# A change to a kernel

A Trainium2 kernel in raw Bass. Each change is traced through the code before it is run; then its result is given, and at the end why.

## The inputs

The reference program's inputs, by name, type and shape:

~~~text
x: float32 [16, 128, 256]
ctx_2048: float32 [16, 128, 256]
g_xattn: float32 [2]
g_ffn: float32 [2]
L0_xattn_Wq: float32 [128, 128]
L0_xattn_bq: float32 [128]
L0_xattn_Wk: float32 [128, 128]
L0_xattn_bk: float32 [128]
L0_xattn_Wv: float32 [128, 128]
L0_xattn_bv: float32 [128]
L0_xattn_Wo: float32 [128, 128]
L0_xattn_bo: float32 [128]
L0_ffn_router_w: float32 [64, 256]
L0_ffn_gate_up_proj: float32 [64, 128, 256]
L0_ffn_down_proj: float32 [64, 256, 64]
L0_ffn_shared_gate_w: float32 [64, 256]
L0_ffn_shared_up_w: float32 [64, 256]
L0_ffn_shared_down_w: float32 [256, 64]
L0_ffn_shared_expert_gate_w: float32 [1, 256]
L1_xattn_Wi: float32 [768, 16]
L1_xattn_bi: float32 [16]
L1_xattn_Wf: float32 [768, 16]
L1_xattn_bf: float32 [16]
L1_xattn_ln_scale: float32 [256]
L1_ffn_wq: float32 [256, 2048]
L1_ffn_bq: float32 [2048]
L1_ffn_wk: float32 [256, 2048]
L1_ffn_bk: float32 [2048]
L1_ffn_wv: float32 [256, 2048]
L1_ffn_bv: float32 [2048]
L1_ffn_wo: float32 [2048, 256]
L1_ffn_bo: float32 [256]
L1_ffn_ln1_w: float32 [256]
L1_ffn_ln1_b: float32 [256]
L1_ffn_ln2_w: float32 [256]
L1_ffn_ln2_b: float32 [256]
L1_ffn_w_gate: float32 [256, 4]
L1_ffn_we1: float32 [4, 256, 256]
L1_ffn_be1: float32 [4, 256]
L1_ffn_we2: float32 [4, 256, 256]
L1_ffn_be2: float32 [4, 256]
~~~

## The kernel

This version passes the check below. Parts that the changes do not touch are left out, as marked.

~~~python
from collections import namedtuple
from contextlib import ExitStack
import numpy as np
import concourse.bass as bass
from concourse import mybir
F32 = mybir.dt.float32
BF16 = mybir.dt.bfloat16
F32R = mybir.dt.float32r
ALU = mybir.AluOpType
ACT = mybir.ActivationFunctionType
AX = mybir.AxisListType
P = 128
NB, S, D = 16, 128, 256
T = NB * S
DK = D // P
# ... lines 16 to 18 left out
NCHUNK = NB // CHUNK
DMA = 16
class Steps:
    def __init__(self, sem):
        self.sem, self.n = sem, 0
# ... lines 24 to 26 left out
class Kernel:
    def __init__(self, nc, io, stack):
        self.nc, self.io, self.stack, self.held, self.spare = nc, io, stack, [], []
        self.banks = [stack.enter_context(nc.psum_tensor(f"bank{i}", [P, BANK], F32)) for i in range(8)]
        self.act_steps, self.dve_steps, self.pool_steps = (Steps(self.sem(f"{n}_steps")) for n in ("act", "dve", "pool"))
    def sem(self, name):
        if self.spare:
            return self.spare.pop()
        self.held.append(self.stack.enter_context(self.nc.semaphore(name)))
        return self.held[-1]
    def sems(self, prefix, names):
        return namedtuple(prefix, names)(*(self.sem(f"{prefix}_{name}") for name in names.split()))
def tensors(k, stack, prefix):
    return lambda name, shape, dtype=F32: stack.enter_context(k.nc.sbuf_tensor(f"{prefix}_{name}", shape, dtype))
# ... lines 41 to 45 left out
HEADS, HD = 16, 8
POS = D
QPART = (0, 0, 0, 1, 1, 1, 2, 2, 2)
KPART = (0, 1, 2, 0, 1, 2, 0, 1, 2)
TERM_ROWS = len(QPART) * HD
MAX_ROWS = 3
ROWS = TERM_ROWS + MAX_ROWS
TILES = 4
GROUPS = HEADS // TILES
A_PAIRS = HEADS // 2
# ... lines 56 to 63 stand in the diff
    return m(
        sb("wqT", [P, P]), sb("wkT", [P, P]), sb("wvT", [P, P]), sb("woT", [P, P]), sb("bias", [P, 4]),
        sb("normed", [P, NB, D]), sb("vaug", [P, NB, 2, HEADS, HD + 1]),
        [sb(f"whole{i}", [P, 2, BANK]) for i in range(A_SLOTS)], [sb(f"parts{i}", [P, 2, 3, BANK], BF16) for i in range(A_SLOTS)],
        [sb(f"qs{i}", [ROWS, HEADS, POS], BF16) for i in range(A_RING)], [sb(f"ks{i}", [96, HEADS, POS], BF16) for i in range(A_RING)],
        [sb(f"negmax{i}", [P, HEADS, 2]) for i in range(2)], [sb(f"mrow{i}", [32, P]) for i in range(2)],
        [sb(f"mparts{i}", [32, 3, P], BF16) for i in range(2)], [sb(f"exp{i}", [P, 2, POS]) for i in range(A_EXPS)],
        [sb(f"inv{i}", [P, 2, TILES]) for i in range(2)], [sb(f"outq{i}", [P, 2, HEADS, HD]) for i in range(2)],
        [sb(f"sumT{i}", [P, POS]) for i in range(2)], [sb(f"outT{i}", [P, POS]) for i in range(2)], [sb(f"proj{i}", [P, POS]) for i in range(2)],
        [sb(f"stats{i}", [P, CHUNK, 6]) for i in range(NCHUNK)], [sb(f"mean_var{i}", [P, CHUNK, 2]) for i in range(NCHUNK)],
        [sb(f"rstd{i}", [P, CHUNK]) for i in range(NCHUNK)])
KEPT, KEPT_SLOTS, KEPT_EACH = 512, 4, 2
def kept_units(k):
    io, units = k.io, []
    for h in range(RH):
        units.append((io["b_wqk"][h], [k.qk_parts[h, i] for i in range(2)]))
    for g in range(RH // GROUP):
        for half in range(2):
            cols = slice(half * KEPT, (half + 1) * KEPT)
            units.append((io["b_wv"][g][:, cols], [k.v_parts[g, i][:, cols] for i in range(2)]))
    for h in range(0, RH, 2):
        units.append((io["b_wo"][h:h + 2].rearrange("h p n -> p h n"), [k.o_parts[h:h + 2, i].rearrange("h p n -> p h n") for i in range(2)]))
    return units
def kept_places(k, u, shape):
    first = (u % KEPT_SLOTS) * 2 * KEPT
    whole, high = (k.columns[:, :, :].rearrange("p k t -> p (k t)")[:, at:at + KEPT] for at in (first, first + KEPT))
    return [t if len(shape) == 2 else t.rearrange("p (h n) -> p h n", h=shape[1]) for t in (whole, high)]
# ... lines 91 to 126 stand in the diff
            sp.dma_start(flat(m.qs[r], 3 * t, 3), parts_of("q")[:, t:t + 1].broadcast_to([HD, 3, HEADS * POS])).then_inc(ring["stack_in"][r], DMA)
            sp.dma_start(flat(m.ks[r], 3 * t, 3), parts_of("k")).then_inc(ring["stack_in"][r], DMA)
    units = kept_units(k)
    def load_kept(u):
        r = u % KEPT_SLOTS
        if u >= KEPT_SLOTS:
            sp.wait_ge(ring["kept_out"][r], 2 * DMA * (u // KEPT_SLOTS))
        sp.dma_start(kept_places(k, u, units[u][0].shape)[0], units[u][0]).then_inc(ring["kept_in"][r], DMA)
    def store_kept(u):
        low, high = kept_places(k, u, units[u][0].shape)
        sp.wait_ge(s.kept_low, u + 1)
# ... lines 138 to 172 stand in the diff
    for r in range(KEPT_SLOTS):
# ... lines 174 to 204 stand in the diff
        last.then_inc(s.max_scores)
    def max_to_rows(b):
        pe.wait_ge(s.maxed, (b + 1) * HEADS)
        if b >= 3:
            pe.wait_ge(s.projected, b - 2)
# ... lines 210 to 221 stand in the diff
            pe.wait_ge(ring["max_in"][r], MAX_ROWS * DMA * (b // A_RING + 1))
# ... lines 223 to 229 stand in the diff
        last.then_inc(s.exp_scores)
    def times_v(b, g):
        bank, at = banks[4 + g % 2], b * GROUPS + g
        pe.wait_ge(s.exped, b * HEADS + TILES * (g + 1))
# ... lines 234 to 237 left out
        for kb in range(2):
            for tile in range(TILES):
                h = TILES * g + tile
                last = pe.matmul(bank[32 * tile:32 * tile + HD + 1, 0:POS], m.vaug[:, b, kb, h, :], m.expo[(b * HEADS + h) % A_EXPS][:, kb, :],
                                 start=kb == 0, stop=kb == 1)
        last.then_inc(s.weighted)
    def normalise(b, g):
        at = b * GROUPS + g
# ... lines 246 to 255 left out
            pe.wait_ge(s.projected, b)
        for qb in range(2):
            last = pe.transpose(banks[7][:, qb * P:(qb + 1) * P], m.outq[b % 2][:, qb, :, :].rearrange("p h d -> p (h d)"), k.ident[:, :])
        last.then_inc(s.out_sums)
# ... lines 260 to 274 stand in the diff
            normalise(*divmod((n - 3) // 2, GROUPS))
        if n >= 12 and (n - 12) % A_PAIRS == 0:
            to_features(n // A_PAIRS - 1)
        if n >= 13 and (n - 13) % A_PAIRS == 0:
# ... lines 279 to 309 stand in the diff
        if b >= 2:
# ... lines 311 to 320 stand in the diff
        if at >= A_EXPS:
            act.wait_ge(s.weighted, (at - A_EXPS) // TILES + 1)
        act.activation(m.expo[at % A_EXPS][:, :, :].rearrange("p k q -> p (k q)"), banks[2 + h % 2][:, :], ACT.Exp,
                       scale=float(1 / np.sqrt(np.float32(P)))).then_inc(s.exped)
    def times_v(b, g):
        at = b * GROUPS + g
        act.wait_ge(s.weighted, at + 1)
# ... lines 328 to 341 stand in the diff
            b = n // A_PAIRS - 1
            act.wait_ge(s.out_sums, b + 1)
            act.activation(m.outT[b % 2][:, :], banks[7][:, 0:POS], ACT.Identity, bias=m.bias[:, 2:3]).then_inc(s.out_turned)
        if n >= 13 and (n - 13) % A_PAIRS == 0:
            b = n // A_PAIRS - 1
            act.wait_ge(s.proj_sums, b + 1)
            if b >= 2:
                act.wait_ge(s.added, b - 1)
            act.activation(m.proj[b % 2][:, :], banks[7][:, 0:POS], ACT.Identity, bias=m.bias[:, 3:4]).then_inc(s.projected)
def layer0_dve(k, m, s, ring):
# ... lines 352 to 358 stand in the diff
            dve.bn_stats(stats[:, b, :], k.resid[:, chunk * CHUNK + b, :]).then_inc(own.tick())
        dve.wait_ge(own.sem, own.n)
        for b in range(CHUNK):
# ... lines 362 to 367 stand in the diff
        for b in range(CHUNK):
# ... lines 369 to 400 stand in the diff
        view = banks[6][:, 0:2 * P].rearrange("p (q h d) -> p q h d", q=2, h=TILES)
        dve.wait_ge(s.turned_back, at + 1)
        dve.reciprocal(m.inv[g % 2][:, :, :], view[:, :, :, HD]).then_inc(own.tick())
        dve.wait_ge(own.sem, own.n)
        if g == 0 and b >= 2:
# ... lines 406 to 420 stand in the diff
            b = n // A_PAIRS - 1
            dve.wait_ge(s.projected, b + 1)
            dve.scalar_tensor_tensor(k.resid[:, b, :], m.proj[b % 2][:, :], k.gates[:, 0:1], k.resid[:, b, :], ALU.mult, ALU.add).then_inc(s.added)
def layer0_pool(k, m, s, ring):
    pool, own = k.nc.gpsimd, k.pool_steps
    pool.memset(k.ident[:, :], 0.0).then_inc(own.tick())
    pool.wait_ge(own.sem, own.n)
# ... lines 428 to 443 stand in the diff
        pool.wait_ge(own.sem, own.n)
        pool.tensor_copy(m.mparts[i][:, 1, :], m.mrow[i][:, :]).then_inc(own.tick())
        pool.wait_ge(own.sem, own.n)
        pool.tensor_tensor(m.mparts[i][:, 2, :], m.mrow[i][:, :], m.mparts[i][:, 1, :], ALU.subtract).then_inc(s.max_split)
        for u in kept_of(b):
            whole, high = kept_places(k, u, (P, KEPT))
            pool.wait_ge(ring["kept_in"][u % KEPT_SLOTS], DMA * (u // KEPT_SLOTS + 1))
# ... lines 451 to 456 stand in the diff
        layer0_sp(k, m, s, ring)
        layer0_pe(k, m, s, ring)
        layer0_act(k, m, s, ring)
# ... lines 460 to 466 left out
HALF = NCHUNK // 2
# ... lines 468 to 478 left out
TURN = {turn: i + 1 for i, turn in enumerate(TURNS)}
# ... lines 480 to 506 left out
def experts_semaphores(k):
    s = k.sems("e", "router_in var root normed turned columns logit_sums logits x_hi x_lo peaked exps comb comb_turned comb_copied "
# ... lines 509 to 515 left out
def experts_sp(k, m, s, ring, before, finished):
    sp, io = k.nc.sync, k.io
# ... lines 518 to 545 left out
    for dst, src in ((k.gate_w[:, :, :], io["m_gate_w"]), (k.gate_bias[:, :], io["m_gate_bias"]), (k.head_mask[:, :], io["m_head_mask"])):
        sp.dma_start(dst, src).then_inc(k.small_in, DMA)
    sp.dma_start(k.ctxT[:, :, :], io["m_ctxT"].rearrange("(k p) t -> p k t", p=P)).then_inc(k.ctxT_in, DMA)
    for chunk in range(HALF):
# ... lines 550 to 553 left out
    for sem in finished:
        sp.sem_clear(sem)
    for n in range(len(E_STEPS) + E_LAG):
        for chunk in range(HALF, NCHUNK):
# ... lines 558 to 564 left out
def experts_pe(k, m, s, ring, before):
    pe, banks = k.nc.tensor, k.banks
# ... lines 567 to 571 left out
    def route(chunk, piece, bank):
        t = m.routers[chunk % HALF]
        if piece == 3:
            pe.wait_ge(s.normed, chunk + 1)
            turn(t.norm.rows, 0, bank).then_inc(s.turned)
        if piece == 4:
            turn(t.norm.rows, 1, bank).then_inc(s.turned)
# ... lines 579 to 594 left out
        u, chunk = E_STEPS[n]
# ... lines 596 to 614 left out
        u, chunk = E_STEPS[n]
# ... lines 616 to 626 left out
        for chunk in range(HALF):
# ... lines 628 to 637 left out
        bank, used = banks[2 * (n % 2) + 1], None
        for chunk in range(NCHUNK):
# ... lines 640 to 654 left out
def experts_act(k, m, s, ring, before):
    act, banks, own = k.nc.scalar, k.banks, k.act_steps
    def route(chunk, piece, bank):
        t, cols = m.routers[chunk % HALF], slice(chunk * BANK, (chunk + 1) * BANK)
        if piece == 1:
            act.wait_ge(s.var, chunk + 1)
            act.activation(t.norm.rstd[:, :], t.norm.rstd[:, :], ACT.Sqrt).then_inc(s.root)
# ... lines 662 to 666 left out
        if piece == 5:
            act.wait_ge(s.logit_sums, chunk + 1)
            act.copy(t.logits[:, :, :], bank[:, 0:CHUNK * (EXPERTS + 1)].rearrange("p (b n) -> p b n", b=CHUNK)).then_inc(s.logits)
            act.copy(m.x_split[0][:, :, cols], k.columns[:, :, cols]).then_inc(s.x_hi)
# ... lines 671 to 674 left out
        if piece == 11:
            act.wait_ge(s.comb_turned, chunk + 1)
            act.copy(m.combT[:, cols], bank[0:EXPERTS + 1, :]).then_inc(s.comb_copied)
    def split_weights(u):
# ... lines 679 to 682 left out
        if E_UNITS[u][1] < PAIRS:
            act.copy(m.split[i][0][:, :], m.raw[r][:, :]).then_inc(s.weights_hi)
        else:
            act.copy(m.split[i][0][:, 0:GU // 2], m.raw[r][:, 0:GU // 2])
            act.copy(m.split[i][0][0:WIDTH, GU:], m.raw[r][0:WIDTH, GU:]).then_inc(s.weights_hi)
    act.wait_ge(before.added, NB)
    for piece in range(ROUTE_PIECES):
        for chunk in range(HALF):
# ... lines 691 to 695 left out
    for n in range(len(E_STEPS) + E_LAG):
        bank = banks[2 * (n % 2) + 1]
        for chunk in range(NCHUNK):
# ... lines 699 to 701 left out
            if piece == 1:
                act.wait_ge(s.column_var, chunk + 1)
                act.activation(m.columns_norm.rstd[:, :], m.columns_norm.rstd[:, :], ACT.Sqrt).then_inc(s.column_root)
# ... lines 705 to 709 left out
        if 1 <= n <= len(E_STEPS):
# ... lines 711 to 714 left out
            act.copy(m.hidden_split[at % E_HIDDEN][0][0:rows, :], m.hidden[at % 2][0:rows, :]).then_inc(s.hidden_hi)
# ... lines 716 to 724 left out
def experts_dve(k, m, s, ring, before):
    dve, banks, own = k.nc.vector, k.banks, k.dve_steps
    def norm_start(t, src, var):
        for b in range(CHUNK):
            dve.bn_stats(t.stats[:, b, :], src[:, b, :]).then_inc(own.tick())
        dve.wait_ge(own.sem, own.n)
        for b in range(CHUNK):
            dve.bn_aggr(t.mean_var[:, b, :], t.stats[:, b, :]).then_inc(own.tick())
        dve.wait_ge(own.sem, own.n)
        dve.tensor_scalar(t.rstd[:, :], t.mean_var[:, :, 1], EPS_LN, None, ALU.add).then_inc(var)
    def norm_end(t, src):
        dve.reciprocal(t.rstd[:, :], t.rstd[:, :]).then_inc(own.tick())
        dve.wait_ge(own.sem, own.n)
        for b in range(CHUNK):
            last = dve.tensor_scalar(t.rows[:, b, :], src[:, b, :], t.mean_var[:, b, 0:1], t.rstd[:, b:b + 1], ALU.subtract, ALU.mult)
        return last
    def route(chunk, piece):
        t, src = m.routers[chunk % HALF], k.resid[:, chunk * CHUNK:(chunk + 1) * CHUNK, :]
# ... lines 743 to 746 left out
        if piece == 2:
            dve.wait_ge(s.root, chunk + 1)
            if chunk >= HALF:
                dve.wait_ge(s.turned, NCHUNK)
            norm_end(t.norm, src).then_inc(s.normed)
        if piece == 6:
            dve.wait_ge(s.logits, chunk + 1)
            dve.tensor_reduce(t.peak[:, :], routed, AX.X, ALU.max).then_inc(own.tick())
            dve.wait_ge(own.sem, own.n)
            dve.tensor_tensor(probs[:, :, :], routed, wide(t.peak), ALU.subtract).then_inc(s.peaked)
        if piece == 8:
            dve.wait_ge(s.exps, chunk + 1)
            dve.tensor_reduce(t.total[:, :], probs[:, :, :], AX.X, ALU.add).then_inc(own.tick())
# ... lines 760 to 770 left out
        if piece == 10:
            dve.tensor_reduce(t.weight[:, :], best[:, :, :], AX.X, ALU.add).then_inc(own.tick())
# ... lines 773 to 782 left out
    def split_weights(u):
        r, i = u % E_RING, u % E_SPLITS
        dve.wait_ge(s.weights_hi, u + 1)
        if E_UNITS[u][1] < PAIRS:
            dve.tensor_tensor(m.split[i][1][:, :], m.raw[r][:, :], m.split[i][0][:, :].bitcast(F32), ALU.subtract).then_inc(s.weights_lo)
        else:
            dve.tensor_tensor(m.split[i][1][:, 0:GU // 2], m.raw[r][:, 0:GU // 2], m.split[i][0][:, 0:GU // 2].bitcast(F32), ALU.subtract)
            dve.tensor_tensor(m.split[i][1][0:WIDTH, GU:], m.raw[r][0:WIDTH, GU:], m.split[i][0][0:WIDTH, GU:].bitcast(F32),
                              ALU.subtract).then_inc(s.weights_lo)
    dve.wait_ge(before.added, NB)
    for piece in range(ROUTE_PIECES):
        for chunk in range(HALF):
# ... lines 795 to 797 left out
    for n in range(len(E_STEPS) + E_LAG):
        for chunk in range(NCHUNK):
            if route_piece(chunk, n) is not None:
                route(chunk, route_piece(chunk, n))
            piece, src = column_piece(chunk, n), k.resid[:, chunk * CHUNK:(chunk + 1) * CHUNK, :]
# ... lines 803 to 805 left out
            if piece == 2:
# ... lines 807 to 809 left out
                norm_end(m.columns_norm, src).then_inc(s.column_rows)
        if n == NB:
            dve.wait_ge(k.small_in, 3 * DMA)
            for par in range(2):
                dve.tensor_reduce(k.parity[:, par:par + 1], k.head_mask[:, :].rearrange("p (r e) -> p e r", e=2)[:, par, :], AX.X, ALU.add).then_inc(k.parity_ready)
        if n < NB:
            heads = k.ctx[:, n, :].rearrange("p (h d) -> p h d", h=CELLS)
            dve.tensor_reduce(m.head_mean[:, n, :], heads, AX.X, ALU.add).then_inc(own.tick())
# ... lines 818 to 820 left out
            dve.tensor_tensor(heads, heads, m.head_mean[:, n, :].unsqueeze(2).to_broadcast([P, CELLS, CD]), ALU.subtract).then_inc(s.centred)
        if 1 <= n <= len(E_STEPS):
# ... lines 823 to 825 left out
            dve.tensor_tensor(lo[0:rows, :], m.hidden[at % 2][0:rows, :], hi[0:rows, :].bitcast(F32), ALU.subtract).then_inc(s.hidden_lo)
# ... lines 827 to 833 left out
        if n >= E_LAG:
            u, chunk = E_STEPS[n - E_LAG]
            half, pair = E_UNITS[u]
            if pair == PAIRS:
                dve.wait_ge(s.out_sums, n - E_LAG + 1)
                for bank in (4 + 2 * chunk, 5 + 2 * chunk):
                    b = half * NB // 2 + 2 * (bank - 4)
                    dve.scalar_tensor_tensor(k.resid[:, b:b + 2, :], banks[bank][:, :].rearrange("p (b n) -> p b n", b=2), k.gates[:, 1:2],
                                             k.resid[:, b:b + 2, :], ALU.mult, ALU.add).then_inc(s.added)
        if n < len(E_STEPS) and E_STEPS[n][1] == 0 and E_STEPS[n][0] + 1 < len(E_UNITS):
            split_weights(E_STEPS[n][0] + 1)
def experts_pool(k, m, s, ring, before):
    pool = k.nc.gpsimd
    def rest_of_x(chunk):
        cols = slice(chunk * BANK, (chunk + 1) * BANK)
        pool.wait_ge(s.x_hi, chunk + 1)
        pool.tensor_tensor(m.x_split[1][:, :, cols], k.columns[:, :, cols], m.x_split[0][:, :, cols].bitcast(F32), ALU.subtract).then_inc(s.x_lo)
    pool.wait_ge(before.added, NB)
    for chunk in range(HALF):
        rest_of_x(chunk)
    for n in range(len(E_STEPS)):
        for chunk in range(HALF, NCHUNK):
# ... lines 856 to 858 left out
        (u, chunk), i, rows = E_STEPS[n], n % 2, expert_rows(n)
# ... lines 860 to 867 left out
        m, (s, ring) = experts_memory(k, stack), experts_semaphores(k)
# ... lines 869 to 874 left out
CELLS, CD = 16, 16
# ... lines 876 to 908 left out
    pe, banks = k.nc.tensor, k.banks
# ... lines 910 to 922 left out
    pool, own = k.nc.gpsimd, k.pool_steps
# ... lines 924 to 941 left out
    sp, io = k.nc.sync, k.io
# ... lines 943 to 945 left out
    pe, banks = k.nc.tensor, k.banks
    pe.wait_ge(before.added, 2 * NCHUNK)
    for half in range(2):
        for i, chunk in enumerate(LEFT):
# ... lines 950 to 959 left out
    for which, bank, done in ((1, 4, s.f_sums), (0, 5, s.i_sums)):
# ... lines 961 to 966 left out
    act, banks, own = k.nc.scalar, k.banks, k.act_steps
# ... lines 968 to 971 left out
    for i, chunk in enumerate(LEFT):
# ... lines 973 to 975 left out
        for i, chunk in enumerate(LEFT):
# ... lines 977 to 995 left out
def scan_dve(k, m, w, s, before):
    dve, banks, own = k.nc.vector, k.banks, k.dve_steps
    dve.wait_ge(before.added, 2 * NCHUNK)
    for chunk in LEFT:
        t, src = w.norms[chunk], k.resid[:, chunk * CHUNK:(chunk + 1) * CHUNK, :]
# ... lines 1001 to 1007 left out
    for i, chunk in enumerate(LEFT):
        t, src = w.norms[chunk], k.resid[:, chunk * CHUNK:(chunk + 1) * CHUNK, :]
# ... lines 1010 to 1048 left out
    pool, own = k.nc.gpsimd, k.pool_steps
# ... lines 1050 to 1058 left out
def cells_sp(k, m, w, s, peak_in, gates_in, finished):
    sp = k.nc.sync
    def gates(n):
# ... lines 1062 to 1085 left out
    pe, banks = k.nc.tensor, k.banks
# ... lines 1087 to 1148 left out
    act, banks, own = k.nc.scalar, k.banks, k.act_steps
# ... lines 1150 to 1182 left out
def cells_dve(k, m, w, s):
    dve, banks, own = k.nc.vector, k.banks, k.dve_steps
    for n in range(NB + M_LATER - 1):
# ... lines 1186 to 1214 left out
        if g >= 0 and piece == 2:
# ... lines 1216 to 1222 left out
            resid = k.resid[:, group, :].rearrange("p b (h d) -> p b h d", h=CELLS)
# ... lines 1224 to 1237 left out
        m, (s, peak_in, gates_in) = mlstm_memory(k, stack), mlstm_semaphores(k)
# ... lines 1239 to 1253 left out
RH, RD = 16, 128
# ... lines 1255 to 1266 left out
    at = n - RH * (chunk - 1)
    return at if chunk and 0 <= at < INPUT_PIECES else None
def gate_piece(chunk, n):
    at = n - RH * (chunk + 1) - 5
# ... lines 1271 to 1301 left out
    sp, io = k.nc.sync, k.io
    sp.wait_ge(before.done, NCHUNK)
    for dst, src in ((m.vectors[:, :], io["b_vectors"]), (m.head_bias[:, :, :], io["b_head_bias"]), (m.swap_bias[:, :, :], io["b_swap_bias"]),
                     (m.bo[:, :], io["b_bo"].broadcast_to([P, D]))):
# ... lines 1306 to 1332 left out
        for kind, chunk, piece in pieces(n):
# ... lines 1334 to 1367 left out
def gate_act(k, m, s, chunk, piece, bank):
# ... lines 1369 to 1372 left out
    if piece in (3, 4):
# ... lines 1374 to 1377 left out
        for d in range(DK):
            last = act.activation(m.columns[:, d, half * 2 * P:(half + 1) * 2 * P], bank[:, 2 * d * P:2 * (d + 1) * P], ACT.Identity,
                                  bias=m.vectors[:, 6 + d:7 + d], scale=m.vectors[:, 4 + d:5 + d])
# ... lines 1381 to 1394 left out
    dve, own = k.nc.vector, k.dve_steps
# ... lines 1396 to 1449 left out
    dve, own = k.nc.vector, k.dve_steps
# ... lines 1451 to 1458 left out
    dve, own = k.nc.vector, k.dve_steps
# ... lines 1460 to 1462 left out
        last = dve.tensor_scalar(dst[:, b, :], src[:, b, :], t.mean_var[:, b, 0:1], t.rstd[:, b:b + 1], ALU.subtract, ALU.mult)
    return last
def attention_pe(k, m, w, s, ring, before):
    pe, banks = k.nc.tensor, k.banks
# ... lines 1467 to 1480 left out
        chunk, _ = divmod(n, RH)
        pe.wait_ge(s.x_lo, chunk + 1)
        pe.wait_ge(ring["qk_in"][n % 2], 2 * DMA * (n // 2 + 1))
        for which, bank in ((0, Q), (1, K)):
# ... lines 1485 to 1506 left out
        chunk, _ = divmod(group, RH // GROUP)
# ... lines 1508 to 1533 left out
    def project(n):
        chunk, h = divmod(n, RH)
        i = n % 2
        pe.wait_ge(s.out_lo, n + 1)
        pe.wait_ge(ring["o_in"][n % 2], 2 * DMA * (n // 2 + 1))
        if h == 0 and chunk:
            pe.wait_ge(s.y_added, 2 * chunk)
        for b in range(CHUNK):
            last = product(pe, banks[OUT + b // 2][:, (b % 2) * D:(b % 2 + 1) * D], [t[:, b * S:(b + 1) * S] for t in w.outT[i]], [t[:, :] for t in w.split_o[i]],
                           h == 0 and b % 2 == 0, h == RH - 1)
        last.then_inc(s.proj_sums)
# ... lines 1545 to 1558 left out
        for kind, chunk, piece in pieces(n):
# ... lines 1560 to 1565 left out
def attention_act(k, m, w, s, ring, before):
    act, banks, own = k.nc.scalar, k.banks, k.act_steps
    def input_chunk(chunk, piece):
# ... lines 1569 to 1572 left out
        if piece in (6, 7):
# ... lines 1574 to 1577 left out
            for d in range(DK):
                last = act.activation(w.columns[:, d, half * 2 * P:(half + 1) * 2 * P], banks[V][:, 2 * d * P:2 * (d + 1) * P], ACT.Identity,
                                      bias=m.vectors[:, 2 + d:3 + d], scale=m.vectors[:, d:d + 1])
# ... lines 1581 to 1584 left out
    def exponentials(n):
        i = n % 2
        act.wait_ge(s.peaked, n + 1)
        if n >= 2:
            act.wait_ge(s.inverted, n - 1)
        if n >= 3:
            act.wait_ge(s.probs_turned, n - 2)
        for b in range(CHUNK):
            last = act.activation(w.probs[n % 3][:, b, :], banks[SC][:, b * S:(b + 1) * S], ACT.Exp, bias=w.peak[i][:, b:b + 1],
                                  accum_out=w.total[i][:, b:b + 1])
        last.then_inc(s.exps)
    def queries_keys(n):
        h, i, half = n % RH, n % 2, P // 2
        for which, bank in ((0, Q), (1, K)):
# ... lines 1599 to 1601 left out
            for dst, src in ((0, half), (half, 0)):
                last = act.activation(w.turned[i][dst:dst + half, which, :], banks[bank][src:src + half, :], ACT.Identity,
                                      bias=m.swap_bias[dst:dst + half, which, h:h + 1])
# ... lines 1605 to 1631 left out
        for kind, chunk, piece in pieces(n):
# ... lines 1633 to 1637 left out
    dve, banks, own = k.nc.vector, k.banks, k.dve_steps
# ... lines 1639 to 1659 left out
        for which, bank in ((0, Q), (1, K)):
# ... lines 1661 to 1704 left out
        for kind, chunk, piece in pieces(n):
# ... lines 1706 to 1717 left out
    pool, own = k.nc.gpsimd, k.pool_steps
# ... lines 1719 to 1744 left out
        for kind, chunk, piece in pieces(n):
# ... lines 1746 to 1761 left out
    sp, io = k.nc.sync, k.io
# ... lines 1763 to 1768 left out
    for chunk in range(LATE):
# ... lines 1770 to 1772 left out
    for chunk in range(NCHUNK):
# ... lines 1774 to 1779 left out
    pe, banks = k.nc.tensor, k.banks
    def up(n):
        (chunk, e, mb), i = MOE_STEPS[n], n % 2
# ... lines 1783 to 1791 left out
        (chunk, e, mb), base = MOE_STEPS[n], 4 + 2 * (MOE_STEPS[n][0] % 2)
# ... lines 1793 to 1815 left out
    act, banks = k.nc.scalar, k.banks
# ... lines 1817 to 1838 left out
    dve, banks = k.nc.vector, k.banks
# ... lines 1840 to 1876 left out
        m, (s, ring) = block_memory(k, stack), block_semaphores(k)
# ... lines 1878 to 1896 left out
def program(nc, io):
    with ExitStack() as stack:
        k = Kernel(nc, io, stack)
        k.resid, k.columns = (stack.enter_context(nc.sbuf_tensor(n, s, F32)) for n, s in (("resid", [P, NB, D]), ("columns", [P, DK, T])))
        k.ident, k.gates = (stack.enter_context(nc.sbuf_tensor(n, s, F32)) for n, s in (("ident", [P, P]), ("gates", [P, 4])))
        k.columns_ready = [k.sem(f"columns_ready{chunk}") for chunk in range(NCHUNK)]
        k.gates_ready, k.ident_ready = (k.sem(n) for n in ("gates_ready", "ident_ready"))
# ... lines 1904 to 1907 left out
        with ExitStack() as context:
            k.ctx = context.enter_context(nc.sbuf_tensor("ctx", [P, NB, D], F32))
            own = len(k.held)
            k.x_in, k.ctx_in = ([k.sem(f"{name}{chunk}") for chunk in range(NCHUNK)] for name in ("x_in", "ctx_in"))
            k.gates_in = k.sem("gates_in")
# ... lines 1913 to 1920 left out
def layouts(a):
    from_name = lambda n: np.asarray(a[n])
    out = {"x": from_name("x"), "ctx": from_name("ctx_2048")}
    gates = np.concatenate([from_name("g_xattn")[:, None], from_name("g_ffn")[:, None]], 1).reshape(4)
    out["gates"] = np.broadcast_to(gates, (P, 4))
    turned = lambda t: t.reshape((HEADS, HD) + t.shape[1:]).swapaxes(0, 1).reshape(t.shape)
    for n in "qkvo":
        wT = from_name(f"L0_xattn_W{n}")
# ... lines 1929 to 1955 left out
    qk = np.stack([from_name("L1_ffn_wq"), from_name("L1_ffn_wk")]).reshape(2, DK, P, RH, RD)
# ... lines 1957 to 1982 left out
    arrays, io = layouts(inputs), {}
    for n, v in arrays.items():
        io[n] = nc.dram_tensor("in_" + n, v.shape, mybir.dt.from_np(v.dtype), kind="ExternalInput").ap()
    io["out"] = nc.dram_tensor("out", (NB, S, D), F32, kind="ExternalOutput").ap()
    for n, (shape, dtype) in SCRATCH.items():
        io[n] = nc.dram_tensor(n, shape, dtype).ap()
    program(nc, io)
    return _run(nc, [{"in_" + n: v for n, v in arrays.items()}], core_ids=[0]).results[0]["out"]
~~~

## The check

Each version is built for the chip and then run in the instruction-level simulator with its race detector on. The run must end, and the outputs must be finite and agree with the reference within bounds. A version can fail by a data race, a semaphore race, a deadlock, NaN or inf, wrong values, a read of memory that it has not written, or a refusal by the build. The simulator fills memory that was never written with NaN and refuses most reads of bytes that still belong to an earlier tile.

## Change 1, to the kernel above

~~~diff
--- before.py
+++ after.py
@@ -56,8 +56,29 @@
 A_SLOTS = 3
 A_RING = 4
 A_EXPS = 8
-AHEAD = HEADS + 3 * HEADS // 4
-A_STEPS = NB * A_PAIRS + 6
+FIRST = 2
+LEAD = A_PAIRS + 3 * A_PAIRS // 4
+A_LAST = NB * A_PAIRS
+A_STEPS = A_LAST + LEAD + 6
+Q_AT, K_AT, V_AT = 0, 3, 6
+def pair_at(t, after):
+    i, at = divmod(t - after + A_PAIRS, 2 * A_PAIRS)
+    return i + 1 if at == 0 and FIRST <= i + 1 < NB // 2 else None
+def score_uses():
+    uses = []
+    for t in range(A_LAST):
+        uses += [("max", 2 * t), ("max", 2 * t + 1)]
+        for kind, after in (("q", Q_AT), ("k", K_AT), ("v", V_AT)):
+            if pair_at(t, after) is not None:
+                uses.append((kind, pair_at(t, after)))
+    return uses
+USES = score_uses()
+USE = {use: i for i, use in enumerate(USES)}
+def score_bank(kind, i):
+    return USE[kind, i] % 2 if (kind, i) in USE else "qkv".index(kind) + 4 * i
+def turned_at(t):
+    b, at = divmod(t - A_PAIRS, A_PAIRS)
+    return b if at == 0 and 0 <= b < NB else None
 def layer0_memory(k, stack):
     sb = tensors(k, stack, "a")
     m = namedtuple("m", "wqT wkT wvT woT bias normed vaug whole parts qs ks negmax mrow mparts expo inv outq sumT outT proj stats mean_var rstd")
@@ -91,36 +112,31 @@
 def kept_of(b):
     return range(KEPT_EACH * b, min(KEPT_EACH * (b + 1), 2 * RH))
 def layer0_semaphores(k):
-    s = k.sems("a", "weights_in var root normed qk_sums v_sums qk_whole qk_rounded q_rest k_rest q_middle k_middle q_low k_low v_copied k_ones "
+    s = k.sems("a", "weights_in var root normed qk_sums v_sums qk_whole qk_rounded q_rest k_rest q_middle k_middle q_low k_low v_copied first_ones k_ones "
                "max_scores maxed max_turned max_copied max_split exp_scores exped cleared weighted sums_copied turned_back divided "
                "out_sums out_turned proj_sums projected added kept_high kept_low")
     return s, {n: [k.sem(f"a_{n}{i}") for i in range(count)] for n, count in (("q_out", A_SLOTS), ("k_out", A_SLOTS), ("stack_in", A_RING), ("max_in", A_RING), ("kept_in", KEPT_SLOTS), ("kept_out", KEPT_SLOTS))}
 def layer0_sp(k, m, s, ring):
     sp, io = k.nc.sync, k.io
-    def load_inputs(chunk):
+    def load(dst, src, chunk, landed):
         b = slice(chunk * CHUNK, (chunk + 1) * CHUNK)
-        sp.dma_start(k.resid[:, b, :], io["x"][b, :, :].rearrange("b p n -> p b n")).then_inc(k.x_in[chunk], DMA)
-        sp.dma_start(k.ctx[:, b, :], io["ctx"][b, :, :].rearrange("b p n -> p b n")).then_inc(k.ctx_in[chunk], DMA)
-    load_inputs(0)
-    sp.dma_start(k.gates[:, :], io["gates"]).then_inc(k.gates_in, DMA)
-    for dst, name in ((m.wqT, "a_wqT"), (m.wkT, "a_wkT"), (m.wvT, "a_wvT"), (m.woT, "a_woT"), (m.bias, "a_bias")):
-        sp.dma_start(dst[:, :], io[name]).then_inc(s.weights_in, DMA)
-    for chunk in range(1, NCHUNK):
-        load_inputs(chunk)
-    def store_parts(i):
-        for n, (name, ready) in enumerate((("q", s.q_low), ("k", s.k_low))):
-            sp.wait_ge(ready, i + 1)
-            for j in range(2):
-                sp.dma_start(io[f"a_{name}_parts"][2 * i + j].rearrange("t p n -> p t n"),
-                             m.parts[i % A_SLOTS][:, n, :, j * POS:(j + 1) * POS]).then_inc(ring[f"{name}_out"][i % A_SLOTS], DMA)
+        sp.dma_start(dst[:, b, :], src[b, :, :].rearrange("b p n -> p b n")).then_inc(landed[chunk], DMA)
+    def store_parts(i, name):
+        n = "qk".index(name)
+        sp.wait_ge(s.k_low if n else s.q_low, i + 1)
+        for j in range(2):
+            sp.dma_start(io[f"a_{name}_parts"][2 * i + j].rearrange("t p n -> p t n"),
+                         m.parts[i % A_SLOTS][:, n, :, j * POS:(j + 1) * POS]).then_inc(ring[f"{name}_out"][i % A_SLOTS], DMA)
     def stack(b):
         r, i = b % A_RING, b // 2
         flat = lambda t, first, count: t[first * HD:(first + count) * HD, :, :].rearrange("p h n -> p (h n)")
         parts_of = lambda n: io[f"a_{n}_parts"][b].rearrange("t (d h) n -> d t (h n)", d=HD)
         sp.wait_ge(ring["q_out"][i % A_SLOTS], 2 * DMA * (i // A_SLOTS + 1))
         sp.wait_ge(ring["k_out"][i % A_SLOTS], 2 * DMA * (i // A_SLOTS + 1))
-        if b < A_RING:
-            sp.wait_ge(s.k_ones, b + 1)
+        if b == 0:
+            sp.wait_ge(s.first_ones, 1)
+        elif b < A_RING:
+            sp.wait_ge(s.k_ones, b)
         else:
             sp.wait_ge(s.exp_scores, (b - A_RING + 1) * HEADS)
         for t in range(3):
@@ -138,35 +154,48 @@
         for dst, src in zip(units[u][1], (high, low)):
             sp.dma_start(dst, src).then_inc(ring["kept_out"][u % KEPT_SLOTS], DMA)
     def kept(b):
-        if b:
-            for u in kept_of(b - 1):
-                store_kept(u)
-            for u in kept_of(b + 1):
-                load_kept(u)
+        for u in kept_of(b - 1):
+            store_kept(u)
+        for u in kept_of(b + 1):
+            load_kept(u)
     def max_rows(b):
         sp.wait_ge(s.max_split, b + 1)
         for part in range(MAX_ROWS):
             row = TERM_ROWS + part
             sp.dma_start(m.qs[b % A_RING][row:row + 1, :, :].rearrange("o h (q n) -> o (h q) n", q=2),
                          m.mparts[b % 2][:, part, :]).then_inc(ring["max_in"][b % A_RING], DMA)
-        kept(b)
-    for i in range(1, NB // 2 + 1):
-        store_parts(i - 1)
-        if i == 3:
+    load(k.resid, io["x"], 0, k.x_in)
+    load(k.ctx, io["ctx"], 0, k.ctx_in)
+    for dst, name in ((m.wqT, "a_wqT"), (m.wkT, "a_wkT"), (m.wvT, "a_wvT"), (m.bias, "a_bias"), (m.woT, "a_woT")):
+        sp.dma_start(dst[:, :], io[name]).then_inc(s.weights_in, DMA)
+    sp.dma_start(k.gates[:, :], io["gates"]).then_inc(k.gates_in, DMA)
+    for chunk in range(1, NCHUNK):
+        load(k.resid, io["x"], chunk, k.x_in)
+    for i in range(FIRST):
+        for name in "qk":
+            store_parts(i, name)
+        if i == 0:
             stack(0)
-    for b in range(1, A_RING):
-        stack(b)
-    for u in range(KEPT_SLOTS):
-        load_kept(u)
-    for i in range(AHEAD):
-        if i >= 2 and (i - 2) % HEADS == HEADS - 1:
-            max_rows((i - 2) // HEADS)
-    for n in range(A_STEPS):
-        for h in range(2):
-            i = 2 * n + h + AHEAD - 2
-            if i % HEADS == HEADS - 1 and i // HEADS < NB:
-                max_rows(i // HEADS)
-        if n % A_PAIRS == A_PAIRS - 1 and n // A_PAIRS + A_RING < NB:
+            stack(1)
+            load(k.ctx, io["ctx"], 1, k.ctx_in)
+    for t in range(A_STEPS):
+        b = turned_at(t)
+        if b is not None:
+            max_rows(b)
+            if b == 0:
+                for later in range(2, A_RING):
+                    stack(later)
+                for u in range(KEPT_SLOTS):
+                    load_kept(u)
+            else:
+                kept(b)
+            if b < NCHUNK - 2:
+                load(k.ctx, io["ctx"], b + 2, k.ctx_in)
+        for name, after in (("q", 6), ("k", 9)):
+            if pair_at(t, after) is not None:
+                store_parts(pair_at(t, after), name)
+        n = t - LEAD
+        if n >= 0 and n % A_PAIRS == A_PAIRS - 1 and n // A_PAIRS + A_RING < NB:
             stack(n // A_PAIRS + A_RING)
     for u in kept_of(NB - 1):
         store_kept(u)
@@ -174,31 +203,39 @@
         sp.wait_ge(ring["kept_out"][r], 2 * DMA * (2 * RH // KEPT_SLOTS))
 def layer0_pe(k, m, s, ring):
     pe, banks = k.nc.tensor, k.banks
-    pe.wait_ge(s.weights_in, 5 * DMA)
-    for i in range(NB // 2):
-        for n, (wT, src) in enumerate(((m.wqT, m.normed), (m.wkT, k.ctx))):
-            if n == 0:
-                pe.wait_ge(s.normed, i // 2 + 1)
+    def freed(use):
+        at = USE[use] - 2
+        if at < 0:
+            pe.wait_ge(s.qk_rounded, 2)
+        else:
+            kind, i = USES[at]
+            if kind == "max":
+                pe.wait_ge(s.maxed, i + 1)
+            elif kind == "v":
+                pe.wait_ge(s.v_copied, i + 1)
             else:
-                pe.wait_ge(k.ctx_in[i // 2], DMA)
-            if i >= 2:
-                pe.wait_ge(s.qk_rounded, 2 * (i - 2) + n + 1)
-            pe.matmul(banks[n + 4 * (i % 2)][:, :], wT[:, :], src[:, 2 * i:2 * i + 2, :].rearrange("p b n -> p (b n)"),
-                      start=True, stop=True).then_inc(s.qk_sums)
-        if i >= 2:
-            pe.wait_ge(s.v_copied, i - 1)
-        for j in range(4):
-            b, kb = 2 * i + j // 2, j % 2
-            last = pe.matmul(banks[2 + 4 * (i % 2)][:, j * P:(j + 1) * P], k.ctx[:, b, kb * P:(kb + 1) * P], m.wvT[:, :], start=True, stop=True)
-        last.then_inc(s.v_sums)
-    def score_max(b, h):
-        bank, r, at = banks[h % 2], b % A_RING, b * HEADS + h
+                pe.wait_ge(s.qk_rounded, 2 * i + (1 if kind == "q" else 2))
+    def project(kind, i):
+        bank = banks[score_bank(kind, i)]
+        if i >= FIRST:
+            freed((kind, i))
+        if kind == "q":
+            pe.wait_ge(s.normed, i // 2 + 1)
+            pe.matmul(bank[:, :], m.wqT[:, :], m.normed[:, 2 * i:2 * i + 2, :].rearrange("p b n -> p (b n)"), start=True, stop=True).then_inc(s.qk_sums)
+        if kind == "k":
+            pe.wait_ge(k.ctx_in[i // 2], DMA)
+            pe.matmul(bank[:, :], m.wkT[:, :], k.ctx[:, 2 * i:2 * i + 2, :].rearrange("p b n -> p (b n)"), start=True, stop=True).then_inc(s.qk_sums)
+        if kind == "v":
+            for j in range(4):
+                b, kb = 2 * i + j // 2, j % 2
+                last = pe.matmul(bank[:, j * P:(j + 1) * P], k.ctx[:, b, kb * P:(kb + 1) * P], m.wvT[:, :], start=True, stop=True)
+            last.then_inc(s.v_sums)
+    def score_max(i):
+        b, h = divmod(i, HEADS)
+        bank, r = banks[score_bank("max", i)], b % A_RING
         if h == 0:
             pe.wait_ge(ring["stack_in"][r], 6 * DMA * (b // A_RING + 1))
-        if at >= 2:
-            pe.wait_ge(s.maxed, at - 1)
-        else:
-            pe.wait_ge(s.qk_rounded, NB)
+        freed(("max", i))
         for qb in range(2):
             last = pe.matmul(bank[:, qb * POS:(qb + 1) * POS], m.qs[r][0:TERM_ROWS, h, qb * P:(qb + 1) * P], m.ks[r][0:TERM_ROWS, h, :],
                              start=True, stop=True)
@@ -210,12 +247,6 @@
         elif b:
             pe.wait_ge(s.max_copied, b)
         pe.transpose(banks[7][0:32, 0:P], m.negmax[b % 2][:, :, :].rearrange("p h q -> p (h q)"), k.ident[:, :]).then_inc(s.max_turned)
-    def maxima(i):
-        if i < NB * HEADS:
-            score_max(*divmod(i, HEADS))
-        b, h = divmod(i - 2, HEADS)
-        if h == HEADS - 1 and 0 <= b < NB:
-            max_to_rows(b)
     def exponentials(b, h):
         bank, r, at = banks[2 + h % 2], b % A_RING, b * HEADS + h
         if h == 0:
@@ -223,7 +254,7 @@
         if at >= 2:
             pe.wait_ge(s.exped, at - 1)
         else:
-            pe.wait_ge(s.v_copied, NB // 2)
+            pe.wait_ge(s.v_copied, FIRST)
         for kb in range(2):
             last = pe.matmul(bank[:, kb * POS:(kb + 1) * POS], m.ks[r][0:ROWS, h, kb * P:(kb + 1) * P], m.qs[r][0:ROWS, h, :],
                              start=True, stop=True)
@@ -260,15 +291,23 @@
     def residual(b):
         pe.wait_ge(s.out_turned, b + 1)
         pe.matmul(banks[7][:, 0:POS], m.woT[:, :], m.outT[b % 2][:, :], start=True, stop=True).then_inc(s.proj_sums)
+    pe.wait_ge(s.weights_in, 5 * DMA)
+    for i in range(FIRST):
+        for kind in "qkv":
+            project(kind, i)
     pe.wait_ge(k.ident_ready, 1)
-    for i in range(AHEAD):
-        maxima(i)
-    for n in range(A_STEPS):
-        b, j = divmod(n, A_PAIRS)
-        for h in (2 * j, 2 * j + 1):
-            maxima(b * HEADS + h + AHEAD)
-            if b < NB:
-                exponentials(b, h)
+    for t in range(A_STEPS):
+        n = t - LEAD
+        for side in range(2):
+            if t < A_LAST:
+                score_max(2 * t + side)
+            if side and turned_at(t) is not None:
+                max_to_rows(turned_at(t))
+            if 0 <= n < A_LAST:
+                exponentials(*divmod(2 * n + side, HEADS))
+        for kind, after in (("q", Q_AT), ("k", K_AT), ("v", V_AT)):
+            if t < A_LAST and pair_at(t, after) is not None:
+                project(kind, pair_at(t, after))
         if n % 2 == 0 and 2 <= n < NB * A_PAIRS + 2:
             times_v(*divmod((n - 2) // 2, GROUPS))
         if n % 2 == 1 and 3 <= n < NB * A_PAIRS + 3:
@@ -279,31 +318,39 @@
             residual(n // A_PAIRS - 1)
 def layer0_act(k, m, s, ring):
     act, banks = k.nc.scalar, k.banks
-    act.wait_ge(k.gates_in, DMA)
-    act.activation(k.gates[:, :], k.gates[:, :], ACT.Tanh).then_inc(k.gates_ready)
     def root(chunk):
         act.wait_ge(s.var, chunk + 1)
         act.activation(m.rstd[chunk][:, :], m.rstd[chunk][:, :], ACT.Sqrt).then_inc(s.root)
+    def rounded(kind, i):
+        n, r = "qk".index(kind), i % A_SLOTS
+        bank = banks[score_bank(kind, i)]
+        act.wait_ge(s.qk_sums, 2 * i + n + 1)
+        if i >= A_SLOTS:
+            act.wait_ge(ring[f"{kind}_out"][r], 2 * DMA * (i // A_SLOTS))
+        act.activation(m.whole[r][:, n, :], bank[:, :], ACT.Identity, bias=m.bias[:, n:n + 1]).then_inc(s.qk_whole)
+        act.activation(m.parts[r][:, n, 0, :], bank[:, :], ACT.Identity, bias=m.bias[:, n:n + 1]).then_inc(s.qk_rounded)
+    def middle(kind, i):
+        n, r = "qk".index(kind), i % A_SLOTS
+        act.wait_ge(s.k_rest if n else s.q_rest, i + 1)
+        act.copy(m.parts[r][:, n, 1, :], m.whole[r][:, n, :]).then_inc(s.k_middle if n else s.q_middle)
+    def ones(r):
+        one = m.vaug[64:96, 0, 0, 0, HD:HD + 1]
+        act.activation(m.ks[r][64:96, :, :].rearrange("p h n -> p (h n)"), one.to_broadcast([32, HEADS * POS]), ACT.Identity).then_inc(s.k_ones)
+    act.wait_ge(k.dve_steps.sem, 1)
+    ones(1)
     root(0)
     act.wait_ge(s.weights_in, 5 * DMA)
-    for i in range(NB // 2 + 1):
-        if i < NB // 2:
-            r = i % A_SLOTS
-            for n, name in enumerate(("q_out", "k_out")):
-                bank = banks[n + 4 * (i % 2)]
-                act.wait_ge(s.qk_sums, 2 * i + n + 1)
-                if i >= A_SLOTS:
-                    act.wait_ge(ring[name][r], 2 * DMA * (i // A_SLOTS))
-                act.activation(m.whole[r][:, n, :], bank[:, :], ACT.Identity, bias=m.bias[:, n:n + 1]).then_inc(s.qk_whole)
-                act.activation(m.parts[r][:, n, 0, :], bank[:, :], ACT.Identity, bias=m.bias[:, n:n + 1]).then_inc(s.qk_rounded)
-        if i % 2 == 0 and i // 2 + 1 < NCHUNK:
-            root(i // 2 + 1)
-        if i >= 1:
-            r = (i - 1) % A_SLOTS
-            act.wait_ge(s.q_rest, i)
-            act.copy(m.parts[r][:, 0, 1, :], m.whole[r][:, 0, :]).then_inc(s.q_middle)
-            act.wait_ge(s.k_rest, i)
-            act.copy(m.parts[r][:, 1, 1, :], m.whole[r][:, 1, :]).then_inc(s.k_middle)
+    for i in range(FIRST):
+        for kind in "qk":
+            rounded(kind, i)
+        for kind in "qk":
+            middle(kind, i)
+    for chunk in range(1, NCHUNK):
+        root(chunk)
+    for r in range(2, A_RING):
+        ones(r)
+    act.wait_ge(k.gates_in, DMA)
+    act.activation(k.gates[:, :], k.gates[:, :], ACT.Tanh).then_inc(k.gates_ready)
     def max_to_rows(b):
         i = b % 2
         act.wait_ge(s.max_turned, b + 1)
@@ -311,10 +358,6 @@
             act.wait_ge(ring["max_in"][(b - 2) % A_RING], MAX_ROWS * DMA * ((b - 2) // A_RING + 1))
         act.copy(m.mrow[i][:, :], banks[7][0:32, 0:P])
         act.copy(m.mparts[i][:, 0, :], banks[7][0:32, 0:P]).then_inc(s.max_copied)
-    def maxima(i):
-        b, h = divmod(i - 2, HEADS)
-        if h == HEADS - 1 and 0 <= b < NB:
-            max_to_rows(b)
     def exponentials(b, h):
         at = b * HEADS + h
         act.wait_ge(s.exp_scores, at + 1)
@@ -328,14 +371,19 @@
         if at >= 2:
             act.wait_ge(s.turned_back, at - 1)
         act.copy(m.sumT[g % 2][:, :], banks[4 + g % 2][:, 0:POS]).then_inc(s.sums_copied)
-    for i in range(AHEAD):
-        maxima(i)
-    for n in range(A_STEPS):
-        b, j = divmod(n, A_PAIRS)
-        for h in (2 * j, 2 * j + 1):
-            maxima(b * HEADS + h + AHEAD)
-            if b < NB:
-                exponentials(b, h)
+    for t in range(A_STEPS):
+        n = t - LEAD
+        for side in range(2):
+            if side and turned_at(t) is not None:
+                max_to_rows(turned_at(t))
+            if 0 <= n < A_LAST:
+                exponentials(*divmod(2 * n + side, HEADS))
+        for kind, after in (("q", Q_AT), ("k", K_AT)):
+            if pair_at(t, after) is not None:
+                rounded(kind, pair_at(t, after))
+        for kind, after in (("q", Q_AT + 2), ("k", K_AT + 2)):
+            if pair_at(t, after) is not None:
+                middle(kind, pair_at(t, after))
         if n % 2 == 0 and 2 <= n < NB * A_PAIRS + 2:
             times_v(*divmod((n - 2) // 2, GROUPS))
         if n >= 12 and (n - 12) % A_PAIRS == 0:
@@ -352,7 +400,7 @@
     dve, banks, own = k.nc.vector, k.banks, k.dve_steps
     dve.memset(m.vaug[:, :, :, :, HD], 1.0).then_inc(own.tick())
     ones = own.n
-    def norm(chunk):
+    def norm_start(chunk):
         stats, mean_var, rstd = m.stats[chunk], m.mean_var[chunk], m.rstd[chunk]
         dve.wait_ge(k.x_in[chunk], DMA)
         for b in range(CHUNK):
@@ -362,6 +410,8 @@
             dve.bn_aggr(mean_var[:, b, :], stats[:, b, :]).then_inc(own.tick())
         dve.wait_ge(own.sem, own.n)
         dve.tensor_scalar(rstd[:, :], mean_var[:, :, 1], EPS_LN, None, ALU.add).then_inc(s.var)
+    def norm_end(chunk):
+        mean_var, rstd = m.mean_var[chunk], m.rstd[chunk]
         dve.wait_ge(s.root, chunk + 1)
         dve.reciprocal(rstd[:, :], rstd[:, :]).then_inc(own.tick())
         dve.wait_ge(own.sem, own.n)
@@ -369,32 +419,39 @@
             last = dve.tensor_scalar(m.normed[:, chunk * CHUNK + b, :], k.resid[:, chunk * CHUNK + b, :], mean_var[:, b, 0:1], rstd[:, b:b + 1],
                                      ALU.subtract, ALU.mult)
         last.then_inc(s.normed)
-    norm(0)
-    for i in range(NB // 2 + 1):
-        if i < NB // 2:
-            dve.wait_ge(s.v_sums, i + 1)
-            if i == 0:
-                dve.wait_ge(own.sem, ones)
-            dve.tensor_copy(m.vaug[:, 2 * i:2 * i + 2, :, :, 0:HD].rearrange("p b k h d -> p (b k) h d"),
-                            banks[2 + 4 * (i % 2)][:, :].rearrange("p (j h d) -> p j h d", j=4, h=HEADS)).then_inc(s.v_copied)
-        if i % 2 == 0 and i // 2 + 1 < NCHUNK:
-            norm(i // 2 + 1)
-        if i >= 1:
-            x, part = m.whole[(i - 1) % A_SLOTS][:, 0, :], m.parts[(i - 1) % A_SLOTS][:, 0, :, :]
-            dve.wait_ge(s.qk_rounded, 2 * i - 1)
-            dve.tensor_tensor(x, x, part[:, 0, :], ALU.subtract).then_inc(s.q_rest)
-            dve.wait_ge(s.q_middle, i)
-            dve.tensor_tensor(part[:, 2, :], x, part[:, 1, :], ALU.subtract).then_inc(s.q_low)
-    dve.wait_ge(s.qk_rounded, NB)
-    dve.wait_ge(s.v_copied, NB // 2)
+    def copy_v(i):
+        dve.wait_ge(s.v_sums, i + 1)
+        if i == 0:
+            dve.wait_ge(own.sem, ones)
+        dve.tensor_copy(m.vaug[:, 2 * i:2 * i + 2, :, :, 0:HD].rearrange("p b k h d -> p (b k) h d"),
+                        banks[score_bank("v", i)][:, :].rearrange("p (j h d) -> p j h d", j=4, h=HEADS)).then_inc(s.v_copied)
+    def rest(i):
+        x, part = m.whole[i % A_SLOTS][:, 0, :], m.parts[i % A_SLOTS][:, 0, :, :]
+        dve.wait_ge(s.qk_rounded, 2 * i + 1)
+        dve.tensor_tensor(x, x, part[:, 0, :], ALU.subtract).then_inc(s.q_rest)
+    def low(i):
+        x, part = m.whole[i % A_SLOTS][:, 0, :], m.parts[i % A_SLOTS][:, 0, :, :]
+        dve.wait_ge(s.q_middle, i + 1)
+        dve.tensor_tensor(part[:, 2, :], x, part[:, 1, :], ALU.subtract).then_inc(s.q_low)
+    norm_start(0)
+    norm_end(0)
+    for i in range(FIRST):
+        rest(i)
+        copy_v(i)
+        low(i)
+    dve.wait_ge(s.qk_rounded, 2 * FIRST)
     for bank in (4, 5):
         dve.memset(banks[bank][:, :], 0.0).then_inc(s.cleared)
+    for chunk in range(1, NCHUNK):
+        norm_start(chunk)
+    for chunk in range(1, NCHUNK):
+        norm_end(chunk)
     def score_max(b, h):
         at = b * HEADS + h
         dve.wait_ge(s.max_scores, at + 1)
         if b >= 2 and h == 0:
             dve.wait_ge(s.max_turned, b - 1)
-        dve.tensor_reduce(m.negmax[b % 2][:, h, :], banks[h % 2][:, :].rearrange("p (q n) -> p q n", q=2), AX.X, ALU.max,
+        dve.tensor_reduce(m.negmax[b % 2][:, h, :], banks[score_bank("max", at)][:, :].rearrange("p (q n) -> p q n", q=2), AX.X, ALU.max,
                           negate=True).then_inc(s.maxed)
     def normalise(b, g):
         at, i = b * GROUPS + g, b % 2
@@ -406,15 +463,19 @@
             dve.wait_ge(s.out_sums, b - 1)
         dve.tensor_tensor(m.outq[i][:, :, TILES * g:TILES * (g + 1), :], view[:, :, :, 0:HD],
                           m.inv[g % 2][:, :, :].unsqueeze(3).to_broadcast([P, 2, TILES, HD]), ALU.mult).then_inc(s.divided)
-    for i in range(AHEAD):
-        score_max(*divmod(i, HEADS))
     dve.wait_ge(k.gates_ready, 1)
-    for n in range(A_STEPS):
-        b, j = divmod(n, A_PAIRS)
-        for h in (2 * j, 2 * j + 1):
-            i = b * HEADS + h + AHEAD
-            if i < NB * HEADS:
-                score_max(*divmod(i, HEADS))
+    for t in range(A_STEPS):
+        n = t - LEAD
+        for side in range(2):
+            if t < A_LAST:
+                score_max(*divmod(2 * t + side, HEADS))
+            if side == 0:
+                if pair_at(t, V_AT + 1) is not None:
+                    copy_v(pair_at(t, V_AT + 1))
+                if pair_at(t, Q_AT + 1) is not None:
+                    rest(pair_at(t, Q_AT + 1))
+                if pair_at(t, Q_AT + 3) is not None:
+                    low(pair_at(t, Q_AT + 3))
         if n % 2 == 1 and 3 <= n < NB * A_PAIRS + 3:
             normalise(*divmod((n - 3) // 2, GROUPS))
         if n >= 13 and (n - 13) % A_PAIRS == 0:
@@ -428,16 +489,9 @@
     pool.affine_select(out=k.ident[:, :], in_=k.ident[:, :], compare_op=ALU.not_equal, fill=1.0, base=0, pattern=[[-1, P]],
                        channel_multiplier=1).then_inc(k.ident_ready)
     pool.wait_ge(k.ident_ready, 1)
-    for r in range(A_RING):
-        pool.memset(m.ks[r][64:96, :, :], 1.0).then_inc(s.k_ones)
-    pool.wait_ge(s.k_ones, A_RING)
-    for i in range(1, NB // 2 + 1):
-        x, part = m.whole[(i - 1) % A_SLOTS][:, 1, :], m.parts[(i - 1) % A_SLOTS][:, 1, :, :]
-        pool.wait_ge(s.qk_rounded, 2 * i)
-        pool.tensor_tensor(x, x, part[:, 0, :], ALU.subtract).then_inc(s.k_rest)
-        pool.wait_ge(s.k_middle, i)
-        pool.tensor_tensor(part[:, 2, :], x, part[:, 1, :], ALU.subtract).then_inc(s.k_low)
-    for b in range(NB):
+    pool.memset(m.ks[0][64:96, :, :], 1.0).then_inc(s.first_ones)
+    pool.wait_ge(s.first_ones, 1)
+    def split_maxima(b):
         i = b % 2
         pool.wait_ge(s.max_copied, b + 1)
         pool.tensor_tensor(m.mrow[i][:, :], m.mrow[i][:, :], m.mparts[i][:, 0, :], ALU.subtract).then_inc(own.tick())
@@ -451,6 +505,19 @@
             pool.tensor_copy(high.bitcast(F32R), whole).then_inc(s.kept_high)
             pool.wait_ge(s.kept_high, u + 1)
             pool.tensor_tensor(whole.bitcast(F32R), whole, high, ALU.subtract).then_inc(s.kept_low)
+    def rest_and_low(i):
+        x, part = m.whole[i % A_SLOTS][:, 1, :], m.parts[i % A_SLOTS][:, 1, :, :]
+        pool.wait_ge(s.qk_rounded, 2 * i + 2)
+        pool.tensor_tensor(x, x, part[:, 0, :], ALU.subtract).then_inc(s.k_rest)
+        pool.wait_ge(s.k_middle, i + 1)
+        pool.tensor_tensor(part[:, 2, :], x, part[:, 1, :], ALU.subtract).then_inc(s.k_low)
+    for i in range(FIRST):
+        rest_and_low(i)
+    for t in range(A_STEPS):
+        if pair_at(t, K_AT + 1) is not None:
+            rest_and_low(pair_at(t, K_AT + 1))
+        if turned_at(t) is not None:
+            split_maxima(turned_at(t))
 def layer0_attention(k):
     with ExitStack() as stack:
         m, (s, ring) = layer0_memory(k, stack), layer0_semaphores(k)
~~~

### Trace

1. The hunks, in order.
 - Constants: LEAD = 14, A_LAST = 128, A_STEPS = 148, FIRST = 2, plus `pair_at`, `USES`, `score_bank` and `turned_at`.
 - Semaphores: `first_ones` is added.
 - SP: loads reordered, q and k stores split, `stack`, `max_rows` and `kept` placed on a `t` clock.
 - PE: `freed` and `project`; q/k/v for pairs 2 to 7 now share banks 0 and 1 with the maxima; the exponentials wait `v_copied` 2 instead of 8.
 - ACT: `rounded`, `middle`, `ones(1..3)` reading `vaug`; gates later.
 - DVE: norm split in two, `copy_v`, `rest`, `low`, banks 4/5 cleared after `qk_rounded` 4.
 - Pool: memset only of `ks[0]`; `rest_and_low` mixed with `split_maxima`.

2. Clock values. `pair_at(t, after)` gives i at t = after - 24 + 16i. Pair 2: q at 8, k at 11, v at 14. Pair 7: 88, 91, 94. Other t, such as t = 0, give None. `turned_at` gives b at t = 8(b+1), from 8 to 128. The last residual is at n = 133, t = 147, inside A_STEPS.

3. Can two tenants of bank 0 or 1 overlap? `USES` lists max, max, then q/k/v per t, which is PE's issue order, and the bank is the index mod 2. `freed` looks up index - 2, the last tenant. The first two maxima wait `qk_rounded` 2, which covers q0 and k0 in banks 0 and 1. At t = 8, max16, max17, q2 are indices 16, 17, 18; q2 waits `maxed` 17. At t = 9, max18 is 19 and waits max17; max19 is 20 and waits q2 through `qk_rounded` 5. ACT rounds q then k for each pair, so 2i+1 and 2i+2 name the right events. The two ACT reads precede the increment in strict FIFO. No collision arises.

4. Does v's sharing lock DVE against PE? v2 is index 32. At t = 15, max30 is 33 and waits max29; max31 is 34 and waits `v_copied` 3. DVE at t = 15 reduces max30, then runs `copy_v(2)`, then waits for max31. The copy lies between them, so there is no cycle. The t = 94 and 95 pair for v7 has the same form.

5. Can `times_v` read `vaug` before it is written, now that the wait for 8 is gone? Batches 0 to 3 are covered by `v_copied` 2. For pair i, PE waits `v_copied` i+1 through `freed` at t = 16i-17, while `times_v` of batch 2i starts at n = 16i+2, t = 16i+16. For i = 7 that is 95 against 128. PE has observed the copy each time. Other batches' copies touch other offsets.

6. Early banks. Pair 0 uses 0, 1, 2 and pair 1 uses 4, 5, 6. Bank 2 is reused by exponentials after `v_copied` 2, which also frees bank 6. Banks 4 and 5 are cleared by DVE after `dve.wait_ge(s.qk_rounded, 2 * FIRST)` = 4, the last reads of q1 and k1. The `cleared` wait on PE is in the omitted lines and unchanged.

7. Who writes the ones rows? Pool fills `ks[0]` and increments `first_ones`; `stack(0)` waits it. ACT fills `ks[1]`, `ks[2]`, `ks[3]`, giving `k_ones` 1, 2, 3, and `stack(b)` waits b. Rows 64 to 71 are then overwritten by the DMA and 72 to 74 stay one. The source `vaug[64:96, 0, 0, 0, 8:9]` is 1.0 from the DVE memset, tick 1 of `dve_steps`, which `act.wait_ge(k.dve_steps.sem, 1)` covers; later ticks come from the same FIFO engine. `copy_v` writes columns 0:8 only, never column 8. An fp32 SBUF input with step 0 and bf16 SBUF output over 32 partitions from 64 fits ACT.

8. Norms. `norm_start` writes separate tensors per chunk, `var` goes 1 to 4 and ACT roots in chunk order. `norm_end` waits `root` chunk+1, then own ticks for the reciprocal. PE waits `normed` i//2+1. `gates_ready` follows root(3), and the norm starts precede the norm ends on DVE, so ACT is not stuck.

9. Splits. For pair i: ACT rounds q at 16i-24, DVE rest 16i-23, ACT middle 16i-22, DVE low 16i-21; k: ACT 16i-21, Pool 16i-20, ACT middle 16i-19, Pool low. Each producer stands at an earlier t, except that Pool at 16i-20 waits ACT at 16i-19. Does ACT there need Pool's later work? ACT needs exponentials whose `max_in` for batch b comes from Pool at 8b+8 and is first needed at 8b+14. With 16i-19 being 5 mod 8, that split already lies behind. No cycle.

10. Slot reuse. Pair 3 takes slot 0; ACT waits `q_out[0]` and `k_out[0]` at 32, which follow `q_low` 1 and `k_low` 1, so all reads of `whole` and `parts` are over. Pair 6 waits 64. The waits and stores for one slot cannot mix increments.

11. SP order. Stores fall at 16i-18 and 16i-15; `stack(b)` at 8b-11, so stack(4) at 21 follows k2's store at 17. PE needs batch b at 8b: 32 for b = 4. Its reuse wait `exp_scores` 16 is met at n = 7, t = 21. stack(2) and stack(3) come after `max_rows(0)` at t = 8, which of the stacks needs only `stack(0)` and `stack(1)`, while PE needs batch 2 at t = 16. Context chunks 2 and 3 are loaded at t = 8 and 16 and first used at t = 43 and 75, each behind its own `ctx_in`; batch 15 ends the rows at t = 128.

12. Kept units. Units 0 to 3 load at t = 8; Pool consumes 0 and 1 inside `split_maxima(0)`, after `max_split`, so SP can reach the loads. At b = 1, SP stores 0, 1 and loads 4, 5 behind `kept_out`. The last, b = 15, loads none.

13. Bank 7. The transpose of maximum b is at n = 8b-6, the same n as AHEAD = 28 gave (2n+1+28 = 16b+17), and sits before the second exponential as before. For b = 3, n = 18, `projected` 1 comes from n = 13. `negmax` reuse still waits `max_turned` b-1. The final drain reaches both `to_features(15)` at 132 and `residual(15)` at 133.

14. Forecast. No fault was found. The riskiest new access is PE's read of late `vaug` batches without the old wait, closed by `pe.wait_ge(s.v_copied, i + 1)` in `freed`. The remaining risk is in the omitted lines and the long cross-engine order.

Verdict before the run: it passes the check (chance of passing: 88 in 100).

### Result

The version passed the check. It also gave the right result on a Trainium2 chip.

## Why change 1 passed

A near version failed with a data race:

~~~text
RaceCondition: Serialization hazard (Pool instruction with Q7 core 0 writing SBUF partitions 64-79 then Pool instruction with Q7 core 4 writing SBUF partitions 64-79): the earlier instruction is Pool instruction #8 and engine Pool is only synchronized with Pool instructions through #7 when the current instruction issues; two Q7 cores both reading, or both writing, the same 16 SBUF partitions at the same time can corrupt data and hang the Pool engine (seen on trn2 hardware). Make the Pool engine wait for the earlier instruction's completion before it issues the current one.
Earlier instruction:
[cut]
~~~

From that version to this one:

~~~diff
--- before.py
+++ after.py
@@ -113,5 +113,5 @@
     return range(KEPT_EACH * b, min(KEPT_EACH * (b + 1), 2 * RH))
 def layer0_semaphores(k):
-    s = k.sems("a", "weights_in var root normed qk_sums v_sums qk_whole qk_rounded q_rest k_rest q_middle k_middle q_low k_low v_copied k_ones "
+    s = k.sems("a", "weights_in var root normed qk_sums v_sums qk_whole qk_rounded q_rest k_rest q_middle k_middle q_low k_low v_copied first_ones k_ones "
                "max_scores maxed max_turned max_copied max_split exp_scores exped cleared weighted sums_copied turned_back divided "
                "out_sums out_turned proj_sums projected added kept_high kept_low")
@@ -134,6 +134,8 @@
         sp.wait_ge(ring["q_out"][i % A_SLOTS], 2 * DMA * (i // A_SLOTS + 1))
         sp.wait_ge(ring["k_out"][i % A_SLOTS], 2 * DMA * (i // A_SLOTS + 1))
-        if b < A_RING:
-            sp.wait_ge(s.k_ones, max(b + 1, 2))
+        if b == 0:
+            sp.wait_ge(s.first_ones, 1)
+        elif b < A_RING:
+            sp.wait_ge(s.k_ones, b)
         else:
             sp.wait_ge(s.exp_scores, (b - A_RING + 1) * HEADS)
@@ -488,5 +490,6 @@
                        channel_multiplier=1).then_inc(k.ident_ready)
     pool.wait_ge(k.ident_ready, 1)
-    pool.memset(m.ks[0][64:96, :, :], 1.0).then_inc(s.k_ones)
+    pool.memset(m.ks[0][64:96, :, :], 1.0).then_inc(s.first_ones)
+    pool.wait_ge(s.first_ones, 1)
     def split_maxima(b):
         i = b % 2
~~~

The easiest place to break was Pool's start. Earlier, `pool.wait_ge(s.k_ones, A_RING)` stood between the ones memsets and the full-width subtractions. The change removes it. Without a new wait, the remaining memset of `m.ks[0][64:96, :, :]` would stand directly ahead of `rest_and_low(0)`, as it does in the near version.

Q7 cores count from the operand's start partition (a settled fact). The memset starts at 64, so core 0 writes 64-79. `pool.tensor_tensor(x, x, part[:, 0, :], ALU.subtract)` starts at 0, so core 4 writes 64-79. The bytes differ, yet the message's rule forbids two cores both reading or both writing the same 16 partitions. The wait on `qk_rounded` concerns ACT's work and says nothing of the memset's completion. The GPSIMD page agrees that consecutive Pool instructions are no barrier between cores.

`pool.wait_ge(s.first_ones, 1)` closes this. The near version lacked it. Its message names Pool instruction #8 with core 0 writing 64-79, which fits the memset that starts at 64, then core 4 writing 64-79, which fits the first subtraction; the only Pool wait that the repair adds stands between these two.

The separate name matters too. In the near version `k_ones` is incremented by both Pool's memset and ACT's `ones`, so a Pool wait for 1 there could be met by ACT instead (not run). With the split, `stack(0)` waits `first_ones` 1 and `stack(1)` to `stack(3)` wait `k_ones` 1 to 3, from ACT alone.

The trace in hindsight. No step reached the Pool hazard. Step 7 came nearest: it checked who fills `ks[0]` and that `stack(0)` waits, but not the Pool wait after the memset or the core mapping. The pass was forecast on other grounds, which hold: bank order in step 3, the `v_copied` order in steps 4 and 5, and the split order in step 9.

Step 8 is false in "the norm starts precede the norm ends on DVE": `norm_end(0)` runs before `norm_start(1)`; the order holds for chunks 1 to 3 only.

The result settles step 14's doubt about "the omitted lines and the long cross-engine order" for this simulator run; the chip run, separately, gave the right result.

To carry over. When a change removes a Pool wait or moves a Pool instruction whose operands start at a partition other than 0, recount which Q7 core serves each 16 partitions in it and in the Pool instructions around it, and find a Pool wait or an explicit drain between them that proves the earlier instruction's completion.
